# A change to a kernel

A Trainium2 kernel in Tile. Each change is traced through the code before it is run; then its result is given, and at the end why.

## The inputs

From the reference program:

~~~python
kernel_name = 'mk_gps_d1_gnn_r8_bff6d9'
~~~

The reference program's inputs, by name, type and shape:

~~~text
x: float32 [384, 1024]
src: int32 [12288]
dst: int32 [12288]
edge_type_5: int32 [12288]
L0_gnn_edge_type_weights: float32 [4]
L0_gnn_wq: float32 [1024, 1024]
L0_gnn_bq: float32 [1024]
L0_gnn_wk: float32 [1024, 1024]
L0_gnn_bk: float32 [1024]
L0_gnn_wv: float32 [1024, 1024]
L0_gnn_bv: float32 [1024]
L0_gnn_wiq: float32 [1024, 1024]
L0_gnn_biq: float32 [1024]
L0_gnn_wik: float32 [1024, 1024]
L0_gnn_bik: float32 [1024]
L0_gnn_wiv: float32 [1024, 1024]
L0_gnn_biv: float32 [1024]
L0_gnn_wo: float32 [1024, 1024]
L0_gnn_bo: float32 [1024]
L0_mix_Wq: float32 [1024, 1024]
L0_mix_bq: float32 [1024]
L0_mix_Wk: float32 [1024, 1024]
L0_mix_bk: float32 [1024]
L0_mix_Wv: float32 [1024, 1024]
L0_mix_bv: float32 [1024]
L0_mix_Wo: float32 [1024, 1024]
L0_mix_bo: float32 [1024]
L0_ffn_base_W: float32 [1024, 1024]
L0_ffn_base_b: float32 [1024]
L0_ffn_disc_mu: float32 [8, 1024]
L0_ffn_disc_sigma: float32 [8, 1024]
L0_ffn_down_W: float32 [8, 1024, 64]
L0_ffn_down_b: float32 [8, 64]
L0_ffn_up_W: float32 [8, 64, 1024]
L0_ffn_up_b: float32 [8, 1024]
L0_ffn_conv_W: float32 [8, 1024, 1024]
L0_ffn_conv_b: float32 [8, 1024]
~~~

## The kernel

This version passes the check below. Lines that stand in the diff are not repeated here, as marked.

~~~python
from contextlib import ExitStack
import numpy as np
import concourse.bass as bass
import concourse.tile as tile
from concourse import mybir
from concourse.masks import make_identity
F32 = mybir.dt.float32
F32R = mybir.dt.float32r
I32 = mybir.dt.int32
AF = mybir.ActivationFunctionType
ALU = mybir.AluOpType
# ... lines 12 to 17 stand in the diff
E = 12288
NC = E // 128
H = 16
NE = 8
R = 64
KC = D // 128
TC = N // 128
WAVE = 4
EPS = 1e-5
NOEDGE = -8e30
MATS = ["mix_q", "mix_k", "mix_v", "mix_o", "wv", "wiv", "wq", "wk", "wiq", "wik", "wo", "base"]
BIAS_COLS = ["mix_bq", "mix_bk", "mix_bv", "bv", "bq", "bk", "biq", "bik", "biv"]
def bcast_rows(ap, offset, n, parts=128):
    return bass.AP(tensor=ap.tensor, offset=ap.offset + offset, ap=[[0, parts], [1, n]])
def gps_layer(tc, A, out):
    nc = tc.nc
    stack = ExitStack()
    stack.enter_context(tc.manual_schedule(engines=ORDERED))
    pool = lambda name, bufs, **kw: stack.enter_context(tc.tile_pool(name=name, bufs=bufs, **kw))
    bc = lambda ap: ap.bitcast(F32)
    main = pool("main", 1)
    wp = pool("wp", 6)
    dram = pool("dram", 1, space=DRAM)
    psA = pool("psA", 2, space=PSUM)
    psS = pool("psS", 2, space=PSUM)
    psT = pool("psT", 2, space=PSUM)
    psO = pool("psO", 2, space=PSUM)
    def bank(p, name):
        return p.tile([128, 512], F32, tag="b", name=name)
    units = []
    for i in range(KC):
        units += [("mix_q", i), ("mix_k", i), ("mix_v", i)]
    units += [("mix_o", k) for k in range(KC)]
    for m in ["wv", "wiv", "wq", "wk"]:
        units += [(m, k) for k in range(KC)]
    for j in range(KC):
        units += [("wiq", j), ("wik", j)]
# ... lines 55 to 84 stand in the diff
    ident = main.tile([128, 128], F32, name="ident")
    make_identity(nc, ident)
    ones_f = main.tile([128, 128], F32, name="ones_f")
    nc.vector.memset(ones_f, 1.0)
    hsum = main.tile([128, 128], F32R, name="hsum")
    nc.vector.tensor_copy(hsum, ones_f)
    for r in range(2):
        nc.vector.tensor_scalar(hsum[r * 64:r * 64 + 64, (1 - r) * 64:(2 - r) * 64],
                                ones_f[r * 64:r * 64 + 64, :64], 0.0, None, op0=ALU.mult)
    eps = main.tile([128, 1], F32, name="eps")
    nc.vector.memset(eps, EPS)
# ... lines 96 to 120 stand in the diff
            pt = bank(psT, "ptx")
            for q in range(4):
                nc.tensor.transpose(pt[:, q * 128:(q + 1) * 128], src[:, (g * 4 + q) * 128:(g * 4 + q + 1) * 128], ident)
            p3 = pt.rearrange("p (q n) -> p q n", q=4)
            hd = hi[:, g * 4:g * 4 + 4, t * 128:(t + 1) * 128]
            nc.scalar.copy(hd, p3)
# ... lines 127 to 134 stand in the diff
            nc.tensor.matmul(ps[:, :N], lhsT=wh[:, k], rhs=xh[:, k], start=(k == 0), stop=False)
            nc.tensor.matmul(ps[:, :N], lhsT=wh[:, k], rhs=xl[:, k], start=False, stop=False)
            nc.tensor.matmul(ps[:, :N], lhsT=wl[:, k], rhs=xh[:, k], start=False, stop=(k == KC - 1))
            yield
    def drain(gen):
        for _ in gen:
            pass
    def m_step(ps, w, xh, xl, k, t, start, stop):
        wh, wl = w
        ts = slice(t * 128, (t + 1) * 128)
        for hf in range(2):
            hs = slice(hf * 512, (hf + 1) * 512)
            nc.tensor.matmul(ps[hf], lhsT=xh[:, k, ts], rhs=wh[:, hs], start=start, stop=False)
            nc.tensor.matmul(ps[hf], lhsT=xh[:, k, ts], rhs=wl[:, hs], start=False, stop=False)
# ... lines 149 to 154 stand in the diff
        ps = m_banks()
        for k in range(KC - tail):
# ... lines 157 to 164 stand in the diff
                m_step(ps[t], ws[k - KC + tail], xh, xl, k, t, k == 0, k == KC - 1)
            done(t, ps[t])
    def evac_s(ps, name, k, hi, lo):
        nc.scalar.activation(hi, ps[:, :N], AF.Identity, bias=bias(name, k), scale=1.0)
        nc.vector.scalar_tensor_tensor(lo, ps[:, :N], bias(name, k), bc(hi), op0=ALU.add, op1=ALU.subtract)
    table = dram.tile([N * N, 1], F32, name="table")
    mstack = ExitStack()
    mp = mstack.enter_context(tc.tile_pool(name="mp", bufs=2, side="right"))
    def mask_steps():
        ewb = mp.tile([128, 4], F32, name="ewb", bufs=1)
        nc.gpsimd.dma_start(ewb, bcast_rows(A["ew"], 0, 4))
        eT = mp.tile([128, 3, NC], I32, name="eT", bufs=1)
        nc.gpsimd.dma_start(eT, A["eT"].rearrange("p (a c) -> p a c", a=3))
        sp = mp.tile([128, 4, 4], F32, name="sp", bufs=1)
        nc.vector.tensor_scalar(sp[:, 0], ewb, -1.0, None, op0=ALU.mult)
        nc.vector.tensor_tensor(sp[:, 0], sp[:, 0], ewb, op=ALU.min)
        nc.scalar.activation(sp[:, 1], sp[:, 0], AF.Exp)
        nc.scalar.activation(sp[:, 2], sp[:, 1], AF.Ln, bias=1.0, scale=1.0)
        nc.vector.scalar_tensor_tensor(sp[:, 3], ewb, 0.0, sp[:, 2], op0=ALU.max, op1=ALU.add)
        w8 = mp.tile([128, 4], F32, name="w8", bufs=1)
        nc.vector.tensor_scalar(w8, sp[:, 3], 8.0, None, op0=ALU.mult)
        key = mp.tile([128, NC], F32, name="key", bufs=1)
        nc.vector.scalar_tensor_tensor(key, eT[:, 0], float(N), eT[:, 1], op0=ALU.mult, op1=ALU.add)
        typ = mp.tile([128, NC], F32, name="typ", bufs=1)
        nc.vector.tensor_copy(typ, eT[:, 2])
        val = mp.tile([128, NC], F32, name="val", bufs=1)
        tmp = mp.tile([128, NC], F32, name="tmp", bufs=1)
        nc.vector.tensor_scalar(val, typ, 0.0, w8[:, 3:4], op0=ALU.is_le, op1=ALU.mult)
        for t in range(4):
            nc.vector.tensor_scalar(tmp, typ, float(t + 1), w8[:, t:t + 1],
                                    op0=ALU.is_equal if t < 3 else ALU.is_ge, op1=ALU.mult)
            nc.vector.tensor_add(val, val, tmp)
        yield
        init = mp.tile([128, TC * N], F32, name="init", bufs=1)
        nc.gpsimd.memset(init, NOEDGE)
        w3 = mp.tile([128, 1], F32, name="w3", bufs=1)
        nc.vector.tensor_copy(w3, w8[:, 3:4])
        nc.gpsimd.dma_start(table.rearrange("(p m) o -> p (m o)", p=128), init)
        for t in range(TC):
            diag = bass.AP(tensor=table.tensor, offset=table.offset + t * 128 * (N + 1), ap=[[N + 1, 128], [1, 1]])
            nc.gpsimd.dma_start(diag, w3)
        up = mp.tile([128, WAVE * 128], F32, name="up", bufs=1)
        nc.gpsimd.memset(up, 1.0)
        nc.gpsimd.affine_select(up[:, :128], up[:, :128], pattern=[[1, 128]], base=0, channel_multiplier=-1,
                                compare_op=ALU.is_gt, fill=0.0)
        yield
        dep = mybir.DependencyInfo(mybir.DependencyClass.Sync, mybir.DependencyReason.DATA)
        dup = mp.tile([128, NC], F32, name="dup", bufs=1)
        idx = mp.tile([128, NC], I32, name="idx", bufs=1)
        prev = []
        for wv in range(NC // WAVE):
            gs = slice(wv * WAVE, (wv + 1) * WAVE)
            rs = mp.tile([128, 2, WAVE * 128], I32, name="rs")
            for i, n in enumerate(["src", "dst"]):
                nc.sync.dma_start(rs[:, i], bcast_rows(A[n], wv * WAVE * 128, WAVE * 128))
            rk = mp.tile([128, WAVE * 128], F32, name="rk", bufs=1)
            nc.vector.scalar_tensor_tensor(rk, rs[:, 0], float(N), rs[:, 1], op0=ALU.mult, op1=ALU.add)
            junk = mp.tile([128, WAVE * 128], F32, name="junk", bufs=1)
            for c in range(WAVE):
                L = (WAVE - c) * 128
                g = wv * WAVE + c
                nc.vector.scalar_tensor_tensor(junk[:, :L], rk[:, c * 128:], key[:, g:g + 1], up[:, :L],
                                               op0=ALU.is_equal, op1=ALU.mult, accum_out=dup[:, g:g + 1])
            nc.vector.scalar_tensor_tensor(idx[:, gs], dup[:, gs], float(N * N), key[:, gs], op0=ALU.mult, op1=ALU.add)
            cur = []
            for c in range(WAVE):
                g = wv * WAVE + c
                dma = nc.gpsimd.indirect_dma_start(
                    out=table, out_offset=bass.IndirectOffsetOnAxis(ap=idx[:, g:g + 1], axis=0),
                    in_=val[:, g:g + 1], in_offset=None, bounds_check=N * N - 1, oob_is_err=False)
                for o in cur:
                    tc.declare_no_dep(dma.ins, o.ins, reason="one wave writes each cell at most once")
                for o in prev:
                    tc.add_manual_dep(dma.ins, o.ins.name, dep, reason="a later edge wins")
                cur.append(dma)
            prev = cur
            yield
        rd = nc.gpsimd.dma_start(mask, table.rearrange("(t p m) o -> p t (m o)", p=128, t=TC))
        for o in prev:
            tc.add_manual_dep(rd.ins, o.ins.name, dep, reason="the last edges are in")
        yield
    masker = mask_steps()
    def mask_go(n=1):
        for _ in range(n):
# ... lines 249 to 257 stand in the diff
        for i in range(2):
            nc.gpsimd.dma_start(brow[:, i], bcast_rows(A["brow"], i * D, D))
        mask_go(2)
        for i in range(2):
            for t in range(TC):
                nc.gpsimd.tensor_tensor(x[:, t], x[:, t], brow[:, i], op=ALU.add)
        mh = main.tile([128, KC, N], F32R, tag="qh", name="mh")
        ml = main.tile([128, KC, N], F32R, tag="ql", name="ml")
        for i in range(KC):
            sq = []
            for m in "qk":
                ps = bank(psA, "ps")
                drain(s_steps(ps, "mix_" + m, i, xnh, xnl))
                s = ep.tile([128, N], F32, tag="sq" + m, name="sq")
                nc.scalar.activation(s, ps[:, :N], AF.Square, bias=bias("mix_b" + m, i), scale=1.0)
                sq.append(s)
            s2 = ep.tile([128, N], F32, name="s2")
            nc.vector.tensor_tensor(s2, sq[0], sq[1], op=ALU.add)
            ex = ep.tile([128, N], F32, name="ex")
            nc.scalar.activation(ex, s2, AF.Exp, scale=-0.5)
            eh = ep.tile([128, N], F32R, name="eh")
            nc.vector.tensor_copy(eh, ex)
            el = ep.tile([128, N], F32R, name="el")
            nc.vector.tensor_tensor(el, ex, bc(eh), op=ALU.subtract)
            pv = bank(psS, "pv")
            drain(s_steps(pv, "mix_v", i, xnh, xnl))
            pc = bank(psO, "pc")
            nc.tensor.matmul(pc[:, :N], lhsT=hsum, rhs=eh, start=True, stop=False)
            nc.tensor.matmul(pc[:, :N], lhsT=hsum, rhs=el, start=False, stop=True)
            vb = ep.tile([128, N], F32, name="vb")
            nc.scalar.activation(vb, pv[:, :N], AF.Identity, bias=bias("mix_bv", i), scale=1.0)
            cv = ep.tile([128, N], F32, name="cv")
            nc.vector.tensor_tensor(cv, vb, pc[:, :N], op=ALU.mult)
            split(mh[:, i], ml[:, i], cv)
            mask_go(1)
        def done_mix(t, ps):
            for hf in range(2):
                xs = x[:, t, hf * 512:(hf + 1) * 512]
                nc.vector.tensor_tensor(xs, ps[hf], xs, op=ALU.add)
        m_type("mix_o", mh, ml, done_mix)
    vstack = ExitStack()
    vk = vstack.enter_context(tc.tile_pool(name="vk", bufs=1))
    vh = vk.tile([128, KC, N], F32R, tag="vh", name="vh")
    vl = vk.tile([128, KC, N], F32R, tag="vl", name="vl")
    vst = vk.tile([128, TC, H, 128], F32R, name="vst")
    def proj(m, b, hi, lo):
        for i in range(KC):
# ... lines 305 to 311 stand in the diff
            p3 = ps[hf].rearrange("p (h d) -> p h d", d=64)
            hd = vst[:, t, hf * 8:(hf + 1) * 8, 0:64]
            nc.scalar.copy(hd, p3)
            nc.vector.tensor_tensor(vst[:, t, hf * 8:(hf + 1) * 8, 64:128], p3, bc(hd), op=ALU.subtract)
    m_type("wiv", vh, vl, done_v)
    qh = main.tile([128, KC, N], F32R, tag="qh", name="qh")
    ql = main.tile([128, KC, N], F32R, tag="ql", name="ql")
    proj("wq", "bq", qh, ql)
    kh = vk.tile([128, KC, N], F32R, tag="vh", name="kh")
    kl = vk.tile([128, KC, N], F32R, tag="vl", name="kl")
    proj("wk", "bk", kh, kl)
    mask_go(NC)
    mstack.close()
    oh = main.tile([128, KC, N], F32R, tag="xoh", name="oh")
# ... lines 326 to 451 stand in the diff
    x2h = main.tile([128, KC, N], F32R, tag="qh", name="x2h")
    x2l = main.tile([128, KC, N], F32R, tag="ql", name="x2l")
    ds8 = lp.tile([128, 2, NE, KC], F32, name="ds8")
    nc.gpsimd.dma_start(ds8, A["disc"].rearrange("p (a e k) -> p a e k", a=2, e=NE))
    iv = lp.tile([128, NE, KC], F32, name="iv")
    nc.vector.tensor_tensor(iv, ds8[:, 1], ds8[:, 1], op=ALU.mult)
    nc.vector.reciprocal(iv, iv)
    mi = lp.tile([128, NE, KC], F32, name="mi")
    nc.vector.tensor_tensor(mi, ds8[:, 0], iv, op=ALU.mult)
    mmi = lp.tile([128, NE, KC], F32, name="mmi")
    nc.vector.tensor_tensor(mmi, ds8[:, 0], mi, op=ALU.mult)
    iota = lp.tile([128, NE], F32, name="iota")
    for e in range(NE):
        nc.gpsimd.memset(iota[:, e:e + 1], float(e))
    baseb = lp.tile([65, D], F32, name="baseb")
    nc.gpsimd.dma_start(baseb[64:65], A["brow"][2:3])
    sums = lp.tile([128, 2, TC, KC], F32, name="sums")
    def stats(g, t, p3):
        nc.vector.tensor_reduce(sums[:, 0, t, g * 4:g * 4 + 4], p3, axis=AX.X, op=ALU.add)
# ... lines 471 to 487 stand in the diff
    nc.vector.tensor_scalar(m12[:, 0], m12[:, 0], -2.0 / N, None, op0=ALU.mult)
    nc.vector.tensor_scalar(m12[:, 1], m12[:, 1], 1.0 / N, None, op0=ALU.mult)
    t1 = lp.tile([128, NE, KC], F32, name="t1")
    t2 = lp.tile([128, NE, KC], F32, name="t2")
    nc.vector.tensor_tensor(t1, mi, m12[:, 0:1].broadcast_to([128, NE, KC]), op=ALU.mult)
    nc.vector.tensor_tensor(t2, iv, m12[:, 1:2].broadcast_to([128, NE, KC]), op=ALU.mult)
    nc.vector.tensor_tensor(t1, t1, t2, op=ALU.add)
    nc.vector.tensor_tensor(t1, t1, mmi, op=ALU.add)
    le = lp.tile([128, NE], F32, name="le")
    nc.vector.tensor_reduce(le, t1, axis=AX.X, op=ALU.add)
    pls = bank(psT, "pls")
    nc.tensor.matmul(pls[:, :NE], lhsT=ones_f, rhs=le, start=True, stop=True)
    loss = lp.tile([128, NE], F32, name="loss")
    nc.vector.tensor_scalar(loss, pls[:, :NE], 1.0 / D, None, op0=ALU.mult)
    lmin = lp.tile([128, 1], F32, name="lmin")
    nc.vector.tensor_reduce(lmin, loss, axis=AX.X, op=ALU.min)
    cand = lp.tile([128, NE], F32, name="cand")
    nc.vector.tensor_scalar(cand, loss, lmin, float(NE), op0=ALU.is_gt, op1=ALU.mult)
    nc.vector.tensor_tensor(cand, cand, iota, op=ALU.add)
    ef = lp.tile([128, 1], F32, name="ef")
    nc.vector.tensor_reduce(ef, cand, axis=AX.X, op=ALU.min)
    ei = lp.tile([128, 1], I32, name="ei")
# ... lines 510 to 523 stand in the diff
    nc.sync.dma_start(dbv, pick(A["downb"]).rearrange("o r u -> (o r) u"))
    dh = lp.tile([128, KC, R], F32R, name="dh")
    dl = lp.tile([128, KC, R], F32R, name="dl")
    split(dh, dl, dn)
    un = lp.tile([128, KC, R + 1], F32, name="un")
    nc.sync.dma_start(un, pick(A["up"]).rearrange("o p (k r) -> p (o k) r", k=KC))
    uh = lp.tile([128, KC, R + 1], F32R, name="uh")
    ul = lp.tile([128, KC, R + 1], F32R, name="ul")
    split(uh, ul, un)
    cb = lp.tile([65, D], F32, name="cb")
    nc.gpsimd.memset(cb[0:64], 0.0)
    nc.sync.dma_start(cb[64:65], pick(A["convb"]))
    nc.vector.tensor_tensor(cb[64:65], cb[64:65], baseb[64:65], op=ALU.add)
    hps = bank(psT, "hps")
    for k in range(KC):
        nc.tensor.matmul(hps[:R, :N], lhsT=dh[:, k], rhs=x2h[:, k], start=(k == 0), stop=False)
        nc.tensor.matmul(hps[:R, :N], lhsT=dh[:, k], rhs=x2l[:, k], start=False, stop=False)
        nc.tensor.matmul(hps[:R, :N], lhsT=dl[:, k], rhs=x2h[:, k], start=False, stop=(k == KC - 1))
    hr = lp.tile([R, N], F32, name="hr")
    nc.scalar.activation(hr, hps[:R, :N], AF.Relu, bias=dbv, scale=1.0)
    hh = lp.tile([R + 1, N], F32R, name="hh")
    hl = lp.tile([R + 1, N], F32R, name="hl")
# ... lines 546 to 579 stand in the diff
    mats = {
        "mix_q": s(g("L0_mix_Wq")), "mix_k": s(g("L0_mix_Wk")), "mix_v": s(g("L0_mix_Wv")), "mix_o": g("L0_mix_Wo"),
        "wv": s(g("L0_gnn_wv").T), "wiv": g("L0_gnn_wiv").T, "wq": s(g("L0_gnn_wq").T), "wk": s(g("L0_gnn_wk").T),
        "wiq": s(g("L0_gnn_wiq").T), "wik": s(g("L0_gnn_wik").T), "wo": g("L0_gnn_wo").T,
        "base": g("L0_ffn_base_W").T,
    }
    W = np.concatenate([np.ascontiguousarray(mats[m]).reshape(KC, 128, D) for m in MATS])
    names = ["L0_" + ("mix_" + b[4:] if b.startswith("mix_") else "gnn_" + b) for b in BIAS_COLS]
    bcol = np.stack([g(n).reshape(KC, 128) for n in names]).transpose(2, 0, 1).reshape(128, -1)
    brow = np.stack([g("L0_mix_bo"), g("L0_gnn_bo"), g("L0_ffn_base_b")])
    col = lambda n: g(n).reshape(NC, 128).T
    eT = np.concatenate([col("src"), col("dst"), col("edge_type_5")], axis=1)
    disc = np.stack([g("L0_ffn_disc_mu"), g("L0_ffn_disc_sigma")]).reshape(2, NE, KC, 128).transpose(3, 0, 1, 2)
    down = g("L0_ffn_down_W").reshape(NE, KC, 128, R).transpose(0, 2, 1, 3).reshape(NE, 128, KC * R)
    up = np.concatenate([g("L0_ffn_up_W"), g("L0_ffn_up_b")[:, None]], axis=1)
    up = up.reshape(NE, R + 1, KC, 128).transpose(0, 3, 2, 1).reshape(NE, 128, KC * (R + 1))
    conv = g("L0_ffn_conv_W").transpose(0, 2, 1)
    return {
        "x": g("x"), "src": g("src"), "dst": g("dst"), "eT": eT, "ew": g("L0_gnn_edge_type_weights"), "W": W,
        "bcol": bcol, "brow": brow, "disc": disc.reshape(128, -1), "down": down,
        "downb": g("L0_ffn_down_b").reshape(NE, R, 1), "up": up, "conv": conv, "convb": g("L0_ffn_conv_b"),
    }
def kernel(**inputs):
    import concourse.bacc as bacc
    from concourse.bass_utils import run_bass_kernel_spmd
    arrays = {"in_" + n: np.ascontiguousarray(a) for n, a in _layouts(inputs).items()}
    nc = bacc.Bacc("TRN2", target_bir_lowering=False, num_devices=1)
    aps = {n[3:]: nc.dram_tensor(n, a.shape, mybir.dt.from_np(a.dtype), kind="ExternalInput").ap()
           for n, a in arrays.items()}
    out = nc.dram_tensor("out", (N, D), F32, kind="ExternalOutput").ap()
    with tile.TileContext(nc) as tc:
        gps_layer(tc, aps, out)
    r = run_bass_kernel_spmd(nc, [arrays], core_ids=[0])
    return r.results[0]["out"]
~~~

## The check

Each version is built for the chip and then run in the instruction-level simulator with its race detector on. The run must end, and the outputs must be finite and agree with the reference within bounds. A version can fail by a data race, a semaphore race, a deadlock, NaN or inf, wrong values, a read of memory that it has not written, or a refusal by the build. The simulator fills memory that was never written with NaN and refuses most reads of bytes that still belong to an earlier tile. Tile gives a tile its slot at its first write; tiles of one tag take their slots in the order in which the code first writes them, while other ready work may be reordered; a deadlock over slots is found when the kernel is built. The race detector takes semaphore waits and drains, with what follows from them, as order. Queue order serves between TensorE's matmuls and transposes, except in the row-tile case below; on another engine it does not order a compute instruction's write after an earlier compute instruction's read, whatever the distance. It also counts as data races, when nothing orders them, two engines on one PSUM bank and 32-partition quadrant, reads included; two matmuls from different row tiles of one tiling mode into one bank and quadrant; and two Pool instructions in which different Q7 cores both read or both write the same 16 partitions, the cores being counted from each operand's start partition. A wait on an engine's compute instruction covers its earlier compute instructions. Most reads of SBUF or PSUM bytes last written under another tensor's name are refused, padding included.

## Change 1, to the kernel above

~~~diff
--- before.py
+++ after.py
@@ -12,6 +12,8 @@
 AX = mybir.AxisListType
 PSUM = bass.MemoryType.PSUM
 DRAM = bass.MemoryType.DRAM
+AHEAD = 3
+ACT_NORM = (2,)
 ORDERED = {mybir.EngineType.PE, mybir.EngineType.DVE, mybir.EngineType.Activation}
 N = 384
 D = 1024
@@ -55,30 +57,29 @@
     units += [("wo", k) for k in range(KC)]
     pos = {u: i for i, u in enumerate(units)}
     ready = {}
-    def split(hi, lo, src):
+    def split(hi, lo, src, low=None):
         nc.scalar.copy(hi, src)
-        nc.vector.tensor_tensor(lo, src, bc(hi), op=ALU.subtract)
-    def load_unit(src, key, pool_=wp, tags=("wh", "wl"), bufs=None):
+        (low or nc.vector).tensor_tensor(lo, src, bc(hi), op=ALU.subtract)
+    def load_unit(src, key, pool_=wp, tags=("wh", "wl"), bufs=None, low=None):
         raw = wp.tile([128, D], F32, tag="raw", name="raw", bufs=2)
         nc.sync.dma_start(raw, src)
         wh = pool_.tile([128, D], F32R, tag=tags[0], name="wh", bufs=bufs)
         wl = pool_.tile([128, D], F32R, tag=tags[1], name="wl", bufs=bufs)
-        split(wh, wl, raw)
+        split(wh, wl, raw, low)
         ready[key] = (wh, wl)
     nxt = [0]
     def prefetch(upto):
         while nxt[0] < len(units) and nxt[0] <= upto:
             m, k = units[nxt[0]]
-            load_unit(A["W"][MATS.index(m) * KC + k], units[nxt[0]])
+            load_unit(A["W"][MATS.index(m) * KC + k], units[nxt[0]], low=nc.gpsimd if nxt[0] == 0 else None)
             nxt[0] += 1
     def unit(m, k, ahead=4, cap=None):
         prefetch(min(pos[(m, k)] + ahead, pos[cap] if cap else len(units)))
         return ready[(m, k)]
     nc.scalar.preload_act_table_set("natural_log_exp_and_others")
     x = main.tile([128, TC, D], F32, name="x")
-    for t, e in enumerate([nc.sync, nc.scalar, nc.gpsimd]):
-        e.dma_start(x[:, t], A["x"][t * 128:(t + 1) * 128])
-    prefetch(1)
+    for t in range(TC):
+        nc.sync.dma_start(x[:, t], A["x"][t * 128:(t + 1) * 128])
     bcol = main.tile([128, len(BIAS_COLS), KC], F32, name="bcol")
     nc.scalar.dma_start(bcol, A["bcol"].rearrange("p (b k) -> p b k", k=KC))
     bias = lambda name, k: bcol[:, BIAS_COLS.index(name), k:k + 1]
@@ -96,25 +97,25 @@
     mask = main.tile([128, TC, N], F32, name="mask")
     xnh = main.tile([128, KC, N], F32R, tag="xoh", name="xnh")
     xnl = main.tile([128, KC, N], F32R, tag="xol", name="xnl")
-    def rstd_of(var, sp, tag):
-        ln = sp.tile([128, 1], F32, tag="ln" + tag, name="ln")
-        nc.scalar.activation(ln, var, AF.Ln, bias=eps, scale=1.0)
-        y = sp.tile([128, 1], F32, tag="y" + tag, name="y")
-        nc.scalar.activation(y, ln, AF.Exp, scale=-0.5)
-        ve = sp.tile([128, 1], F32, tag="ve" + tag, name="ve")
-        nc.vector.tensor_scalar(ve, var, EPS, -0.5, op0=ALU.add, op1=ALU.mult)
-        z = sp.tile([128, 1], F32, tag="z" + tag, name="z")
-        nc.vector.scalar_tensor_tensor(z, y, ve, y, op0=ALU.mult, op1=ALU.mult)
-        r = sp.tile([128, 1], F32, tag="r" + tag, name="r")
-        nc.vector.scalar_tensor_tensor(r, z, 1.5, y, op0=ALU.add, op1=ALU.mult)
-        return r
-    def layernorm(src, dst, sp, tag=""):
+    def ln_stats(src, sp, tag=""):
         st = sp.tile([128, 2, 6], F32, tag="st" + tag, name="st")
         for c in range(2):
             nc.vector.bn_stats(st[:, c], src[:, c * 512:(c + 1) * 512])
         mv = sp.tile([128, 2], F32, tag="mv" + tag, name="mv")
         nc.vector.bn_aggr(mv, st)
-        r = rstd_of(mv[:, 1:2], sp, tag)
+        ln = sp.tile([128, 1], F32, tag="ln" + tag, name="ln")
+        nc.scalar.activation(ln, mv[:, 1:2], AF.Ln, bias=eps, scale=1.0)
+        y = sp.tile([128, 1], F32, tag="y" + tag, name="y")
+        nc.scalar.activation(y, ln, AF.Exp, scale=-0.5)
+        ve = sp.tile([128, 1], F32, tag="ve" + tag, name="ve")
+        nc.vector.tensor_scalar(ve, mv[:, 1:2], EPS, -0.5, op0=ALU.add, op1=ALU.mult)
+        return mv, y, ve
+    def ln_norm(src, dst, stats, sp, tag=""):
+        mv, y, ve = stats
+        z = sp.tile([128, 1], F32, tag="z" + tag, name="z")
+        nc.vector.scalar_tensor_tensor(z, y, ve, y, op0=ALU.mult, op1=ALU.mult)
+        r = sp.tile([128, 1], F32, tag="r" + tag, name="r")
+        nc.vector.scalar_tensor_tensor(r, z, 1.5, y, op0=ALU.add, op1=ALU.mult)
         nc.vector.tensor_scalar(dst, src, mv[:, 0:1], r, op0=ALU.subtract, op1=ALU.mult)
     def transpose_tile(src, t, hi, lo, each=None):
         for g in range(2):
@@ -127,8 +128,8 @@
             nc.vector.tensor_tensor(lo[:, g * 4:g * 4 + 4, t * 128:(t + 1) * 128], p3, bc(hd), op=ALU.subtract)
             if each is not None:
                 each(g, t, p3)
-    def s_steps(ps, m, i, xh, xl, wide=N):
-        wh, wl = unit(m, i)
+    def s_steps(ps, m, i, xh, xl, ahead=4):
+        wh, wl = unit(m, i, ahead=ahead)
         wh = wh.rearrange("p (k o) -> p k o", k=KC)
         wl = wl.rearrange("p (k o) -> p k o", k=KC)
         for k in range(KC):
@@ -149,6 +150,15 @@
         for hf in range(2):
             hs = slice(hf * 512, (hf + 1) * 512)
             nc.tensor.matmul(ps[hf], lhsT=xl[:, k, ts], rhs=wh[:, hs], start=False, stop=stop)
+    def m_half(ps, w, xh, xl, k, t, start, stop):
+        wh, wl = w
+        ts = slice(t * 128, (t + 1) * 128)
+        for hf in range(2):
+            hs = slice(hf * 512, (hf + 1) * 512)
+            nc.tensor.matmul(ps[hf], lhsT=xh[:, k, ts], rhs=wh[:, hs], start=start, stop=False)
+            nc.tensor.matmul(ps[hf], lhsT=xh[:, k, ts], rhs=wl[:, hs], start=False, stop=False)
+            nc.tensor.matmul(ps[hf], lhsT=xl[:, k, ts], rhs=wh[:, hs], start=False, stop=stop)
+            yield
     def m_banks():
         return [[bank(p, "pm") for _ in range(2)] for p in (psA, psS, psO)]
     def m_type(m, xh, xl, done, tail=3):
@@ -157,8 +167,7 @@
             w = unit(m, k)
             for t in range(TC):
                 m_step(ps[t], w, xh, xl, k, t, k == 0, False)
-            if k % 2 == 0:
-                mask_go(1)
+            mask_go(1)
         ws = [unit(m, k, ahead=3) for k in range(KC - tail, KC)]
         for t in range(TC):
             for k in range(KC - tail, KC):
@@ -249,9 +258,13 @@
             next(masker, None)
     with tc.tile_pool(name="early", bufs=2) as ep:
         xn = ep.tile([128, TC, D], F32, name="xn", bufs=1)
+        st = [ln_stats(x[:, 0], ep, "0")]
         for t in range(TC):
-            layernorm(x[:, t], xn[:, t], ep)
-        for t in range(TC):
+            if t + 1 < TC:
+                st.append(ln_stats(x[:, t + 1], ep, str(t + 1)))
+            ln_norm(x[:, t], xn[:, t], st[t], ep, str(t))
+            if t == 1:
+                prefetch(0)
             transpose_tile(xn[:, t], t, xnh, xnl)
         prefetch(4)
         brow = ep.tile([128, 2, D], F32, name="brow", bufs=1)
@@ -305,7 +318,6 @@
             ps = bank(psA, "ps")
             drain(s_steps(ps, m, i, xnh, xnl))
             evac_s(ps, b, i, hi[:, i], lo[:, i])
-            mask_go(1)
     proj("wv", "bv", vh, vl)
     def done_v(t, ps):
         for hf in range(2):
@@ -326,126 +338,116 @@
     ol = main.tile([128, KC, N], F32R, tag="xol", name="ol")
     astack = ExitStack()
     ap = astack.enter_context(tc.tile_pool(name="ap", bufs=2, side="right"))
-    def head_steps(h, q2, k2, ot):
-        r = slice(64 * (h % 2), 64 * (h % 2) + 64)
-        o = slice(64 - 64 * (h % 2), 128 - 64 * (h % 2))
-        nm = ap.tile([128, TC], F32, name="nm")
-        sm = ap.tile([128, TC], F32, name="sm")
-        rc = ap.tile([128, TC], F32, name="rc")
-        pn = []
-        for n in range(TC):
+    class Head:
+        def __init__(self, h, q2, k2, ot):
+            self.h, self.q2, self.k2, self.ot = h, q2, k2, ot
+            self.r = slice(64 * (h % 2), 64 * (h % 2) + 64)
+            self.o = slice(64 - 64 * (h % 2), 128 - 64 * (h % 2))
+            self.nm, self.sm, self.rc = [ap.tile([128, TC], F32, tag=t, name=t) for t in ("nm", "sm", "rc")]
+            self.p, self.pT = [], []
+        def score(self, n):
             ns = slice(n * 128, (n + 1) * 128)
             ps = bank(psS, "psc")
             for i, (a, b) in enumerate([(0, 0), (0, 1), (1, 0)]):
-                nc.tensor.matmul(ps[:, :N], lhsT=q2[a][r, ns], rhs=k2[b][r], start=(i == 0), stop=(i == 2))
+                nc.tensor.matmul(ps[:, :N], lhsT=self.q2[a][self.r, ns], rhs=self.k2[b][self.r], start=(i == 0), stop=(i == 2))
             p = ap.tile([128, N], F32, tag="p", name="p", bufs=6)
             nc.vector.tensor_tensor_reduce(out=p, in0=ps[:, :N], in1=mask[:, n], scale=-0.125, scalar=3e38,
-                                           op0=ALU.add, op1=ALU.min, accum_out=nm[:, n:n + 1])
-            nc.scalar.activation(p, p, AF.Exp, bias=nm[:, n:n + 1], scale=-1.0, accum_out=sm[:, n:n + 1])
-            nc.vector.reciprocal(rc[:, n:n + 1], sm[:, n:n + 1])
-            nc.vector.tensor_scalar(p, p, rc[:, n:n + 1], None, op0=ALU.mult)
-            pn.append(p)
-            yield
-        yield "softmax"
-        pT = []
-        for mt in range(TC):
+                                           op0=ALU.add, op1=ALU.min, accum_out=self.nm[:, n:n + 1])
+            nc.scalar.activation(p, p, AF.Exp, bias=self.nm[:, n:n + 1], scale=-1.0, accum_out=self.sm[:, n:n + 1])
+            self.p.append(p)
+        def norm(self, n):
+            nc.vector.reciprocal(self.rc[:, n:n + 1], self.sm[:, n:n + 1])
+            if n in ACT_NORM:
+                nc.scalar.activation(self.p[n], self.p[n], AF.Copy, scale=self.rc[:, n:n + 1])
+            else:
+                nc.vector.tensor_scalar(self.p[n], self.p[n], self.rc[:, n:n + 1], None, op0=ALU.mult)
+        def flip(self, mt):
             pt = bank(psT, "pt")
             for n in range(TC):
-                nc.tensor.transpose(pt[:, n * 128:(n + 1) * 128], pn[n][:, mt * 128:(mt + 1) * 128], ident)
+                nc.tensor.transpose(pt[:, n * 128:(n + 1) * 128], self.p[n][:, mt * 128:(mt + 1) * 128], ident)
             ph = ap.tile([128, N], F32R, tag="ph", name="ph", bufs=3)
             nc.scalar.copy(ph, pt[:, :N])
             pl = ap.tile([128, N], F32R, tag="pl", name="pl", bufs=4)
             nc.vector.tensor_tensor(pl, pt[:, :N], bc(ph), op=ALU.subtract)
-            pT.append((ph, pl))
-            yield
-        yield "transposed"
-        po = bank(psO, "po")
-        for mt in range(TC):
-            for i in range(2):
-                nc.tensor.matmul(po[:, :N], lhsT=vst[:, mt, h], rhs=pT[mt][i], start=(mt == 0 and i == 0),
-                                 stop=(mt == TC - 1 and i == 1))
-            yield
-        bt = ap.tile([128, N], F32, name="bt")
-        nc.scalar.copy(bt[r], po[o, :N])
-        nc.vector.scalar_tensor_tensor(ot[r], po[r, :N], bias("biv", h // 2)[r], bt[r], op0=ALU.add, op1=ALU.add)
-        yield "done"
-    def until(gen, stop):
-        for s in gen:
-            if s == stop:
-                return
-    def mix_gens(a, b, na=1, nb=1):
-        la = lb = True
-        while la or lb:
-            for _ in range(na):
-                if la:
-                    s = next(a, "end")
-                    la = s is None
-            for _ in range(nb):
-                if lb:
-                    s = next(b, "end")
-                    lb = s is None
-    def chain(*gens):
-        for g in gens:
-            yield from g
-    def part(gen):
-        for s in gen:
-            if s is not None:
-                return
-            yield
+            self.pT.append((ph, pl))
+        def values(self):
+            po = bank(psO, "po")
+            for mt in range(TC):
+                for i in range(2):
+                    nc.tensor.matmul(po[:, :N], lhsT=vst[:, mt, self.h], rhs=self.pT[mt][i], start=(mt == 0 and i == 0),
+                                     stop=(mt == TC - 1 and i == 1))
+            bt = ap.tile([128, N], F32, name="bt")
+            r = self.r
+            nc.scalar.copy(bt[r], po[self.o, :N])
+            nc.vector.scalar_tensor_tensor(self.ot[r], po[r, :N], bias("biv", self.h // 2)[r], bt[r],
+                                           op0=ALU.add, op1=ALU.add)
     def qk_tiles(m):
         return [ap.tile([128, N], F32R, tag=m + s, name=m + s) for s in "hl"]
-    def attention_stages(j, q2, k2):
-        ot = ap.tile([128, N], F32, name="ot", bufs=1)
-        a = head_steps(2 * j, q2, k2, ot)
-        b = head_steps(2 * j + 1, q2, k2, ot)
-        def first():
-            yield from part(a)
-        def second():
-            yield from part(b)
-            yield from part(a)
-            yield from part(a)
-        def third():
-            yield from part(b)
-            yield from part(b)
-        def finish():
+    def run(pieces, gens):
+        gens = list(gens)
+        for p in pieces:
+            if not isinstance(p, int):
+                p()
+                continue
+            for _ in range(p):
+                while gens and next(gens[0], "end") == "end":
+                    gens.pop(0)
+        for g in gens:
+            drain(g)
+    def pair_pieces(a, b, before, conv):
+        S, Nm, T = (lambda h, n: lambda: h.score(n)), (lambda h, n: lambda: h.norm(n)), (lambda h, m: lambda: h.flip(m))
+        first = [S(a, 0), 1, S(a, 1), Nm(a, 0), 1, before, S(a, 2), Nm(a, 1), 2, Nm(a, 2), conv, 2,
+                 T(a, 0), 1, T(a, 1), 1, T(a, 2)]
+        second = [S(b, 0), 1, S(b, 1), Nm(b, 0), 1, S(b, 2), Nm(b, 1), 1, Nm(b, 2), a.values, conv, 3,
+                  T(b, 0), 1, T(b, 1), 1, T(b, 2)]
+        return first, second
+    def pair_end(j, b, ot):
+        def go():
+            b.values()
             split(oh[:, j], ol[:, j], ot)
-        return first, second, third, finish
-    prev = None
+        return go
+    nothing = lambda: None
+    prev, before = None, nothing
     for j in range(KC):
         q2 = qk_tiles("q")
         k2 = qk_tiles("k")
-        for m, dst, bn, src in (("wiq", q2, "biq", (qh, ql)), ("wik", k2, "bik", (kh, kl))):
+        at = [0]
+        def conv():
+            prefetch(pos[("wiq", j)] + AHEAD + at[0])
+            at[0] += 1
+        first, second = pair_pieces(*prev, before, conv) if prev else ([conv, 8], [conv, 8])
+        for m, dst, bn, src, pieces in (("wiq", q2, "biq", (qh, ql), first), ("wik", k2, "bik", (kh, kl), second)):
             ps = bank(psA, "ps")
-            mm = s_steps(ps, m, j, *src)
-            if prev is None:
-                drain(mm)
-            elif m == "wiq":
-                mix_gens(prev[0](), mm, 1, 2)
-            else:
-                mix_gens(prev[1](), mm, 1, 1)
-                drain(prev[2]())
+            run(pieces, [s_steps(ps, m, j, *src, ahead=0)])
             evac_s(ps, bn, j, dst[0], dst[1])
-        if prev is not None:
-            prev[3]()
-        prev = attention_stages(j, q2, k2)
-    EARLY = 5
+        if prev:
+            before = pair_end(j - 1, prev[1], ot)
+        ot = ap.tile([128, N], F32, name="ot", bufs=1)
+        prev = (Head(2 * j, q2, k2, ot), Head(2 * j + 1, q2, k2, ot))
     pw = [[bank(psA, "pm") for _ in range(2)]]
+    nw = [0]
+    def conv():
+        prefetch(min(pos[("wo", 4)] + nw[0], pos[("wo", 5)]))
+        nw[0] += 1
+    def wo_step(t, k):
+        m_step(pw[t], unit("wo", k, ahead=0), oh, ol, k, t, k == 0, k == KC - 1)
     def wo_early():
-        for k in range(EARLY):
-            m_step(pw[0], unit("wo", k, cap=("wo", EARLY)), oh, ol, k, 0, k == 0, False)
-            yield
-    we = wo_early()
-    mix_gens(prev[0](), part(we), 1, 1)
-    drain(prev[1]())
-    drain(we)
-    drain(prev[2]())
-    prev[3]()
-    pw += [[bank(p, "pm") for _ in range(2)] for p in (psS, psO)]
-    for k in range(EARLY):
-        for t in (1, 2):
-            m_step(pw[t], ready[("wo", k)], oh, ol, k, t, k == 0, False)
+        for k in range(6):
+            for _ in m_half(pw[0], unit("wo", k, ahead=0), oh, ol, k, 0, k == 0, False):
+                yield
+    first, second = pair_pieces(*prev, before, conv)
+    run(first + second, [wo_early()])
+    pw.append([bank(psS, "pm") for _ in range(2)])
+    for k in range(3):
+        wo_step(1, k)
+    pair_end(KC - 1, prev[1], ot)()
+    pw.append([bank(psO, "pm") for _ in range(2)])
+    for k in range(3):
+        wo_step(2, k)
         if k < 2:
-            prefetch(pos[("wo", EARLY + 1 + k)])
+            prefetch(pos[("wo", 6 + k)])
+    for t in (1, 2):
+        wo_step(t, 3)
     astack.close()
     vstack.close()
     lp = pool("lp", 1)
@@ -471,17 +473,54 @@
         s = lp.tile([128, 4, 128], F32, name="sqx", bufs=2)
         nc.scalar.activation(s, p3, AF.Square)
         nc.vector.tensor_reduce(sums[:, 1, t, g * 4:g * 4 + 4], s, axis=AX.X, op=ALU.add)
-    def done_wo(t, ps):
+    xn2, st2 = {}, {}
+    def ln2_a(t):
         for hf in range(2):
             xs = x[:, t, hf * 512:(hf + 1) * 512]
-            nc.vector.tensor_tensor(xs, ps[hf], xs, op=ALU.add)
-        xn2 = lp.tile([128, D], F32, name="xn2", bufs=2)
-        layernorm(x[:, t], xn2, lp)
-        transpose_tile(xn2, t, x2h, x2l, stats)
-    for t in range(TC):
-        for k in range(EARLY, KC):
-            m_step(pw[t], unit("wo", k), oh, ol, k, t, False, k == KC - 1)
-        done_wo(t, pw[t])
+            nc.vector.tensor_tensor(xs, pw[t][hf], xs, op=ALU.add)
+        st2[t] = ln_stats(x[:, t], lp)
+    def ln2_b(t):
+        xn2[t] = lp.tile([128, D], F32, name="xn2", bufs=2)
+        ln_norm(x[:, t], xn2[t], st2[t], lp)
+    def ln2_c(t):
+        transpose_tile(xn2[t], t, x2h, x2l, stats)
+    nb = [0]
+    def base_unit():
+        k = nb[0]
+        nb[0] += 1
+        load_unit(A["W"][MATS.index("base") * KC + k], ("base", k), *((wp,) if k < 5 else (lp, ("bh", "bl"), 3)))
+    pb = []
+    def base(t, *ks):
+        if len(pb) == t:
+            pb.append([bank((psA, psS, psO)[t], "pb") for _ in range(2)])
+        for k in ks:
+            m_step(pb[t], ready[("base", k)], x2h, x2l, k, t, k == (5 if t == 2 else 0), False)
+    for k in (6, 7):
+        wo_step(0, k)
+    ln2_a(0)
+    base_unit()
+    ln2_b(0)
+    base_unit()
+    for k in range(4, KC):
+        wo_step(1, k)
+    ln2_a(1)
+    wo_step(2, 4)
+    ln2_c(0)
+    ln2_b(1)
+    for k in range(5, KC):
+        wo_step(2, k)
+        base_unit()
+    ln2_a(2)
+    base(0, 0)
+    ln2_c(1)
+    ln2_b(2)
+    base_unit()
+    base(0, 1, 2)
+    ln2_c(2)
+    base_unit()
+    base(0, 3)
+    base_unit()
+    base(0, 4)
     m12 = lp.tile([128, 2, KC], F32, name="m12")
     nc.vector.tensor_tensor(m12, sums[:, :, 0], sums[:, :, 1], op=ALU.add)
     nc.vector.tensor_tensor(m12, m12, sums[:, :, 2], op=ALU.add)
@@ -510,14 +549,10 @@
     nc.vector.tensor_copy(ei, ef)
     ex_reg = nc.sync.value_load(ei[0:1, 0:1], min_val=0, max_val=NE - 1)
     pick = lambda a: a[bass.ds(ex_reg, 1)]
-    for k in range(KC):
-        load_unit(A["W"][MATS.index("base") * KC + k], ("base", k), *((wp,) if k < 5 else (lp, ("bh", "bl"), 3)))
-    pb = m_banks()
-    def base(t):
-        for k in range(KC):
-            m_step(pb[t], ready[("base", k)], x2h, x2l, k, t, k == 0, False)
-    base(0)
-    base(1)
+    base(0, 5)
+    base(0, 6)
+    base(0, 7)
+    base(1, *range(KC))
     dn = lp.tile([128, KC, R], F32, name="dn")
     nc.sync.dma_start(dn, pick(A["down"]).rearrange("o p (k r) -> p (o k) r", k=KC))
     dbv = lp.tile([R, 1], F32, name="dbv")
@@ -546,34 +581,37 @@
     nc.vector.tensor_copy(hh[R:R + 1], ones_f[R:R + 1, 0:1].broadcast_to([1, N]))
     nc.vector.tensor_scalar(hl[R:R + 1], bc(hh[R:R + 1]), 0.0, None, op0=ALU.mult)
     split(hh[:R], hl[:R], hr)
-    base(2)
-    pM = [bank(psT, "pM") for _ in range(2)]
-    for k in range(KC):
-        load_unit(pick(A["conv"])[:, k * 128:(k + 1) * 128].rearrange("o p d -> (o p) d"), ("conv", k))
-        ch, cl = ready[("conv", k)]
-        for i, (a, b) in enumerate([(uh, ch), (uh, cl), (ul, ch)]):
-            for hf in range(2):
-                nc.tensor.matmul(pM[hf][:R + 1], lhsT=a[:, k], rhs=b[:, hf * 512:(hf + 1) * 512],
-                                 start=(k == 0 and i == 0), stop=(k == KC - 1 and i == 2))
+    def conv_unit(k):
+        load_unit(pick(A["conv"])[:, k * 128:(k + 1) * 128].rearrange("o p d -> (o p) d"), ("conv", k),
+                  *((wp,) if k < 5 else (lp, ("bh", "bl"), 3)))
+    conv_unit(0)
+    for k in (5, 6, 7, 0, 1, 2, 3, 4):
+        base(2, k)
+        if k != 4:
+            conv_unit(k if k > 4 else k + 1)
     mm = lp.tile([R + 1, D], F32, name="mm")
     Mh = lp.tile([R + 1, D], F32R, name="Mh")
     Ml = lp.tile([R + 1, D], F32R, name="Ml")
     for hf in range(2):
         hs = slice(hf * 512, (hf + 1) * 512)
-        nc.vector.tensor_tensor(mm[:, hs], pM[hf][:R + 1], cb[:, hs], op=ALU.add)
+        pM = bank(psT, "pM")
+        for n, k in enumerate((0, 5, 6, 7, 1, 2, 3, 4)):
+            ch, cl = ready[("conv", k)]
+            for i, (a, b) in enumerate([(uh, ch), (uh, cl), (ul, ch)]):
+                nc.tensor.matmul(pM[:R + 1], lhsT=a[:, k], rhs=b[:, hs], start=(n == 0 and i == 0),
+                                 stop=(n == KC - 1 and i == 2))
+        nc.vector.tensor_tensor(mm[:, hs], pM[:R + 1], cb[:, hs], op=ALU.add)
         split(Mh[:, hs], Ml[:, hs], mm[:, hs])
-    for t in range(TC):
-        ts = slice(t * 128, (t + 1) * 128)
-        ot = lp.tile([128, D], F32, name="ot", bufs=2)
-        for hf in range(2):
-            hs = slice(hf * 512, (hf + 1) * 512)
+    for hf in range(2):
+        hs = slice(hf * 512, (hf + 1) * 512)
+        for t in range(TC):
+            ts = slice(t * 128, (t + 1) * 128)
+            ot = lp.tile([128, 512], F32, name="ot", bufs=3)
             for i, (a, b) in enumerate([(hh, Mh), (hh, Ml), (hl, Mh)]):
                 nc.tensor.matmul(pb[t][hf], lhsT=a[:, ts], rhs=b[:, hs], start=False, stop=(i == 2))
-            nc.vector.tensor_tensor(ot[:, hs], pb[t][hf], x[:, t, hs], op=ALU.add)
-            nc.sync.dma_start(out[ts, hs], ot[:, hs])
+            nc.vector.tensor_tensor(ot, pb[t][hf], x[:, t, hs], op=ALU.add)
+            nc.sync.dma_start(out[ts, hs], ot)
     stack.close()
-def _rows(w):
-    return w.reshape(KC * 128, D)
 def _layouts(i):
     s = lambda w: w.reshape(KC, 128, KC, 128).transpose(2, 1, 0, 3)
     g = lambda n: np.asarray(i[n])
~~~

### Trace

1. Hunks in order.
- Constants `AHEAD = 3` and `ACT_NORM = (2,)`.
- `split`/`load_unit` take `low`; unit 0's low half goes to GpSimd (wp tags `wh`, `wl`, `raw`).
- The x loads all move to `nc.sync`; `prefetch(1)` is dropped.
- LayerNorm becomes `ln_stats` plus `ln_norm`.
- `s_steps` takes `ahead`; `m_half` is new; `mask_go` runs on each k of the first loop in `m_type` and no longer in `proj`.
- The early loop interleaves stats, norm and transposes.
- Attention becomes `Head`, `run`, `pair_pieces`, `pair_end` (ap tags nm, sm, rc, p, ph, pl, bt, ot; psS, psT, psO).
- wo: t=0 covers k 0..5 early, the rest comes later, and base units interleave with LN2.
- Conv units use wp for k<5 and lp `bh`/`bl` otherwise; `pM` is one psT bank per half.
- Output tile `ot` is [128,512] with 3 buffers, hf outermost.

2. Early part. `ln_stats` writes tags st0, mv0, ln0, y0, ve0, and similarly 1 and 2. At t=0, stats 0 and 1 exist before `ln_norm` 0; at t=1 stats 2 is written first; at t=2 nothing is added. Each `ln_norm` reads its own `st[t]`, so mv, y and ve are written first. Growth is about 1 KiB of small tiles. `xn[:, t]` is written just before `transpose_tile(xn[:, t], ...)`. The `brow` additions to x are still emitted after all norms.

3. Is `low=nc.gpsimd` legal? The operands are raw (SBUF F32), `bc(hi)` (SBUF F32) and lo (SBUF F32R), with no PSUM. GpSimd already runs `tensor_tensor` on F32 here. The new thing is only the F32R output of a subtract that feeds the matmul. The Trainium skill does not bar this; it bars PSUM. All three operands start at partition 0, so each core keeps its own partitions. This stays a small residual risk on the build side.

4. Is every unit present when read with `ahead=0`? `unit(m, k, ahead=0)` itself prefetches up to its position. After wk7 with ahead 4, units reach wik1. At j=0, `conv` asks for wiq0+3, already loaded; the second asks for +4 = wiq2, displacing wk6, which has been read. At a middle j with p = pos wiq_j, the first conv loads p+3, displacing p-3; the second loads p+4, displacing p-2. Both have been read. At j=7 the loads reach wo1 and then wo2. The tail convs load wo3 and wo4 (displacing wik6 and wiq7), then wo5 (displacing wik7). All those readers precede the loads on PE.

5. Piece counts. The integers in `first` are 1,1,2,2,1,1 = 8; in `second` 1,1,1,3,1,1 = 8. `s_steps` yields 8 times, so both projections finish before `evac_s`, and leftovers are drained. `wo_early` gives 6·2 = 12 yields against 16; the exhausted generator is popped by `gens.pop(0)`.

6. Head data flow. At j=1, heads 0 and 1 score from the q2 and k2 of j=0, `before` is `nothing`, and `a.values` runs after `T(a, 2)`. Afterwards `before = pair_end(0, prev[1], ot)` binds the old ot before the name is rebound. At j=2 `before` runs `b.values()` and splits `oh[:, 0]`; only later does the new `a.values` first write the next ot (one buffer), so that slot is free. ph has 3 buffers: head b's flips follow `a.values`, and the next a's flips follow `before`. pl has 4, so the same order serves. p has 6: S(a',0) displaces a's p[0], already flipped. nm, sm and rc have 2: the heads alternate, and the displaced head is normalised. q and k have 2: writing j displaces j-2, whose last score was in iteration j-1. No slot cycle appears.

7. Does `wo_early` read an unwritten oh? At j=7, `before` is `pair_end(5)`, so `oh[:, 5]` exists; the early steps read k ≤ 5. The tail `before` writes `oh[:, 6]`, and the explicit `pair_end(KC - 1, ...)` writes `oh[:, 7]` ahead of `wo_step(0, 6)` and `wo_step(0, 7)`. This closes.

8. ACT normalisation. `activation(p, p, AF.Copy, scale=rc)` has an SBUF input and a [128,1] scale. The Trainium skill's "ScalarE: Activation LUTs" allows a per-partition pointer scale and lists copy in every set. The reciprocal is on DVE and p's Exp on ACT; Tile tracks rc and p across tiles. The value equals the earlier multiply.

9. Row tiles: head a uses partitions 0..63 and head b 64..127 in psS. Each score tile has one row tile, and a new tile in a bank waits for DVE's read of the old one, which itself waited for its matmuls. Heads therefore do not meet in one bank unordered.

10. The wo chains. pw[0] gets k 0..5 through `m_half`, then 6 and 7, start at k=0, stop at 7. `m_half` writes two separate banks, so each `start` touches its own. pw[1] gets 0,1,2, then 3, then 4..7. pw[2] gets 0,1,2, 3, 4, 5..7. wo6 displaces wo0 after `wo_step(2, 0)`, and wo7 displaces wo1 after `wo_step(2, 1)`. The t=0 and t=1 readers of both came earlier.

11. Base slots. base0 displaces wo2 and base1 displaces wo3, both last read in `wo_step(2, 2)` and `wo_step(2, 3)` above. base2 comes after `wo_step(2, 5)` and displaces wo4; base3 displaces wo5; base4 comes after `wo_step(2, 7)` and displaces wo6. Units 5, 6 and 7 take the three lp slots. `base_unit` runs 2+3+3 = 8 times. Each `base(0, k)` follows its load.

12. Conv slots. conv0 displaces wo7. After `base(2, 5)`, conv5 displaces base5 in lp, then 6 and 7. After `base(2, 0)`, conv1 displaces base0; then conv2, 3 and 4 displace base1, 2 and 3. Live in wp: base4 and conv0..4, six. Both `pM` passes find all eight. Their order 0,5,6,7,1,2,3,4 starts at n=0 and stops at n=7.

13. Could `start` clear a partial sum? `k == (5 if t == 2 else 0)` matches the first k issued for t=2 (5) and for t=0 and 1 (0). The pb banks reuse psA, psS and psO after `ln2_a` read pw. The closing matmuls use `start=False`. One tile per bank leaves no neighbour to lose bits.

14. LN2 tiles in lp, one buffer: a(0), b(0), a(1), b(1), a(2), b(2), so mv, y and ve are read before rewriting. xn2 has 2: b(2) displaces xn2[0], used in `ln2_c(0)`. m12 follows `ln2_c(2)`, so sums is complete.

15. Mask: the generator has 27 yields, and `mask_go(NC)` exhausts it before `mstack.close()`; only its placement changes. The `ot` space falls from 8 KiB to 6 KiB. No remaining printed use of `EARLY`, `rstd_of` or `_rows` was found.

16. Weighing: no race, slot cycle, missing write or wrong flag was found. The riskiest new access is conv loading over base slots during `base(2, k)`, closed by `conv_unit(k if k > 4 else k + 1)` following each read. The residual risk is the GpSimd F32R output and early space. The forecast is a pass.

Verdict before the run: it passes the check (chance of passing: 86 in 100).

### Result

The version passed the check.

## Why change 1 passed

A near version read memory that it had not written, or went out of bounds:

~~~text
RuntimeError: Attempt to read data for psum tensor pb_5134 (id: 221) accessed memory that's potentially conflicting with
  - pm_4639 (line 48, 
~~~

From that version to this one:

~~~diff
--- before.py
+++ after.py
@@ -495,5 +495,5 @@
             pb.append([bank((psA, psS, psO)[t], "pb") for _ in range(2)])
         for k in ks:
-            m_step(pb[t], ready[("base", k)], x2h, x2l, k, t, k == 0, False)
+            m_step(pb[t], ready[("base", k)], x2h, x2l, k, t, k == (5 if t == 2 else 0), False)
     for k in (6, 7):
         wo_step(0, k)
~~~

The fragile place is the third `base` accumulation. Hunk 12 issues `for k in (5, 6, 7, 0, 1, 2, 3, 4): base(2, k)`, so k=5 comes first there, while `base(0, ...)` and `base(1, *range(KC))` begin at k=0. The banks of `pb[2]` come from `psO`, where `pw[2]` (name `pm`) stood before.

In this version `k == (5 if t == 2 else 0)` puts `start` on the first matmul issued for each bank. The first write overwrites the old content and k=0 adds. The later low-rank matmuls use `start=False` and add as well.

The near version had `k == 0`. Its k=5 matmul would accumulate into a bank still carrying `pm`, which matches the message: a read for `pb_5134` conflicting with `pm_4639`. The message gives no t, but only t=2 differs between the versions, so the pair is likely `pb[2]` over `pw[2]`. The rule applied is the checker's refusal to read bytes last written under another tensor's name.

By the Trainium skill's "PSUM — Partial Sum Buffer", a matmul without `first_mm` adds where the bit is set, and a `first_mm` matmul overwrites. So the late start at k=0 would also discard the terms of k=5, 6 and 7 (not run).

On a chip. No chip run of this version is shown, and a pass in the simulator leaves that open.

The trace in hindsight. The forecast was right. Step 13 decided it: it matched the start index with the first k issued, 5 for t=2 and 0 for the others. Step 12 had the issue order right.

Step 4 is false in one place: "The tail convs load wo3 and wo4 (displacing wik6 and wiq7), then wo5 (displacing wik7)". The pieces step `wo_early` 8 times in `first` and 3 times before the `conv` in `second`. The 11th step enters k=5, and `unit("wo", k, ahead=0)` loads wo5, so the second tail `conv` loads nothing. The displaced unit is still wik7.

The pass settles for the checker the doubts on the GpSimd F32R output and the early space.

To carry over. When an accumulation's k order is rotated, check that `start` is true on the k issued first for each bank and on no later one, especially where the bank last held another tile.
